# A change to a kernel

A Trainium2 kernel in raw Bass. Each change is traced through the code before it is run; then its result is given, and at the end why.

## The inputs

From the reference program:

~~~python
kernel_name = 'mk_recurrent_d1_jaxref_r8_0f5f28'
~~~

The reference program's inputs, by name, type and shape:

~~~text
L0_attn_hidden_states: float32 [2, 1024, 512]
L0_attn_Wqkv: float32 [1536, 512]
L0_attn_q_ln_w: float32 [512]
L0_attn_q_ln_b: float32 [512]
L0_attn_k_ln_w: float32 [512]
L0_attn_k_ln_b: float32 [512]
L0_attn_Wout: float32 [512, 512]
L0_ffn_gate_w: int32 [512, 1792]
L0_ffn_gate_z: int32 [4, 1792]
L0_ffn_gate_s: float32 [4, 1792]
L0_ffn_up_w: int32 [512, 1792]
L0_ffn_up_z: int32 [4, 1792]
L0_ffn_up_s: float32 [4, 1792]
L0_ffn_down_w: int32 [1792, 512]
L0_ffn_down_z: int32 [14, 512]
L0_ffn_down_s: float32 [14, 512]
~~~

## The kernel

This version passes the check below. Parts that the changes do not touch are left out, as marked.

~~~python
from contextlib import ExitStack
import concourse.bass as bass
from concourse import mybir
F32 = mybir.dt.float32
F32R = mybir.dt.float32r
BF16 = mybir.dt.bfloat16
I32 = mybir.dt.int32
ALU = mybir.AluOpType
ACT = mybir.ActivationFunctionType
AX = mybir.AxisListType
P = 128
BATCH, SEQ, D = 2, 1024, 512
HEADS, HD = 32, 16
INNER = 1792
TOK = BATCH * SEQ
TILES = TOK // P
KT = D // P
IT = INNER // P
GH = 4
GROUPS = HEADS // GH
NG = BATCH * GROUPS
QT = SEQ // P
VW = HD + 1
JOBS = 12
HALF = INNER // 2
NHALF = 2 * JOBS
CLIP = 8.0
EPS = 1e-5
SCALE = HD ** -0.5
# ... lines 30 to 35 stand in the diff
    vscr = nc.dram_tensor("vscr", [BATCH, QT, P, GROUPS, GH * VW], F32).ap()
    x_t = x.rearrange("b (t p) d -> (b t) p d", p=P)
    out_t = out.rearrange("b (t p) d -> (b t) p d", p=P)
    with ExitStack() as ctx:
        def sem(name):
            return ctx.enter_context(nc.semaphore(name))
        def sb_in(c):
            return lambda name, shape, dt: c.enter_context(nc.sbuf_tensor(name, shape, dt))
        sb = sb_in(ctx)
        bank = [ctx.enter_context(nc.psum_tensor(f"bank{n}", [P, 512], F32)) for n in range(4)]
        pair = [ctx.enter_context(nc.psum_tensor(f"pair{n}", [P, 2, 512], F32)) for n in range(2)]
        wo_hi = sb("wo_hi", [P, KT, D], F32R)
        wo_lo = sb("wo_lo", [P, KT, D], F32R)
        ident = sb("ident", [P, P], F32)
        identb = sb("identb", [P, P], BF16)
# ... lines 51 to 56 left out
        mx1 = sb("mx1", [P, 2, GH, 4], F32)
        s_sb = sb("s_sb", [P, 4, 512], F32)
        xin_c = sb("xin_c", [P, 4, D], F32)
        oin_v = sb("oin_v", [P, QT * GH * VW], F32)
# ... lines 61 to 65 left out
        with ExitStack() as ca:
# ... lines 67 to 72 left out
            lnt = sa("lnt", [P, 2, D], F32)
            res = sa("res", [P, 2, D], F32)
            parts = [None, sa("parts1", [P, 2, KT, 3, 2 * P], BF16)]
            vst = sa("vst", [P, 2, HEADS, VW], F32)
            qk = sa("qk", [P, 2, D], F32)
            parts[0] = sa("parts0", [P, 2, KT, 3, 2 * P], BF16)
            xn = sa("xn", [P, D], F32)
# ... lines 80 to 85 left out
            mvq = sa("mvq", [P, 2, 2], F32)
            vex = sa("vex", [P, 3], F32)
# ... lines 88 to 94 stand in the diff
            pr = [sbb(f"pr{n}", [P, GH, 512], F32) for n in range(3)]
            ot = sbb("ot", [P, 512], F32)
            zst = sbb("zst", [P, HALF], F32)
            sst = sbb("sst", [P, HALF], F32)
# ... lines 99 to 106 left out
            rec = sbb("rec", [P, 2, 4, GH], F32)
        with ExitStack() as cc:
# ... lines 109 to 122 stand in the diff
        LOADS = (16 * 15, 16 * 14)
        def load_v(sp, i, s):
            sp.dma_start(vs[s][:, :, :], vscr[i // GROUPS, :, :, i % GROUPS, :].rearrange("t p w -> p t w"))\
              .then_inc(stk_in[s][0], 16)
        def load(sp, i, s, b, values=True):
            cols = slice(b * 512, (b + 1) * 512)
            p0 = (i % 2) * 64
            for r, both in enumerate(((0, 0), (1, 0), (2, 0), (0, 1), (1, 1), (0, 2))):
                rows = slice(r * HD, (r + 1) * HD)
                src = stk[:, bass.ds(i // GROUPS, 1), bass.ds(p0, 64), bass.ds((i % GROUPS) // 2, 1), :, :]
                for a, dst in enumerate((qs[s][rows, b, :, :], ks[s][rows, :, cols])):
                    part = src[a].rearrange("a (j c) k w s -> w c (a j) (k s)", j=GH)[both[a]]
                    sp.dma_start(dst, part[:, :, cols]).then_inc(stk_in[s][b], 16)
# ... lines 136 to 142 left out
        m_full, m_free, mx1_done, tri_done = sem("m_full"), sem("m_free"), sem("mx1_done"), sem("tri_done")
# ... lines 144 to 192 left out
        def take(dve, pc, b, n):
            qt, j, k0, w = pc
            src = b[:, 0:w]
            dst = mx0[:, j, qt:qt + 1] if qt < 4 else mx1[:, k0 // 512, j, qt - 4:qt - 3]
# ... lines 197 to 208 left out
        def over_halves(dve, n):
            dve.wait_ge(m_free, n)
            dve.tensor_tensor(mx1[:, 0, :, :], mx1[:, 0, :, :], mx1[:, 1, :, :], ALU.max).then_inc(mx1_done, 1)
        raw_in, x_in = [sem(f"raw_in{kt}") for kt in range(KT)], [sem(f"x_in{u}") for u in range(2)]
        cst_in, wo_in = sem("cst_in"), sem("wo_in")
        sraw_in, sgu_ps, sgu_done = sem("sraw_in"), sem("sgu_ps"), sem("sgu_done")
        wo_hi_done, wo_lo_done = sem("wo_hi_done"), sem("wo_lo_done")
        setup_done = sem("setup_done")
        whi_done, wlo_done = sem("whi_done"), sem("wlo_done")
        x_stat, x_mv, x_var, x_rstd, xn_done = sem("x_stat"), sem("x_mv"), sem("x_var"), sem("x_rstd"), sem("xn_done")
        xt_ps, xhi_done, xlo_done = sem("xt_ps"), sem("xhi_done"), sem("xlo_done")
        proj_v, proj_q, proj_k = sem("proj_v"), sem("proj_q"), sem("proj_k")
        v_copy, v_clip, v_out = sem("v_copy"), sem("v_clip"), [sem(f"v_out{u}") for u in range(2)]
        qk_clip, qk_stat, qk_mv = sem("qk_clip"), sem("qk_stat"), sem("qk_mv")
        qk_var, qk_rstd, qk_ln = sem("qk_var"), sem("qk_rstd"), sem("qk_ln")
        qk_ps, aff_done, part_h, part_r, part_m, part_l, part_out = (
            sem("qk_ps"), sem("aff_done"), sem("part_h"), sem("part_r"), sem("part_m"), sem("part_l"),
            [sem(f"part_out{n}") for n in range(2)])
        mask_in = sem("mask_in")
        s_full = [sem(f"s_full{n}") for n in range(2)]
# ... lines 229 to 235 stand in the diff
        b_t = [pair[0][:, n, :] for n in range(2)]
        b_a = [pair[1][:, n, :] for n in range(2)]
        A_COUNTS = {8: (0, 2, 0), 9: (0, 2, 0), 11: (2, 2, 2), 12: (2, 2, 2), 13: (2, 2, 3), 14: (2, 2, 3), 15: (2, 2, 2, 2, 2)}
        a_plan, n_first = {}, 0
        for t, counts in A_COUNTS.items():
            for place, count in enumerate(counts):
                a_plan[t, place] = list(range(n_first, n_first + count))
                n_first += count
        assert n_first == PREP
        FIRST_EARLY, LAST_EARLY = HEAD // 2, HEAD // 2 + len(EARLY) - 1
        def wo_parts(t):
            return {2: (0, 1), 3: (2, 3)}.get(t, ())
        def residual(dve, t, a):
# ... lines 249 to 252 left out
            dve.tensor_tensor(res[:, a, :].rearrange("p (k s) -> p k s", k=KT), lnt[:, a, :].rearrange("p (k s) -> p k s", k=KT),
                              parts[s][:, a, :, 0, u * P:(u + 1) * P], ALU.subtract).then_inc(part_r, 1)
        def low(pool, t, a):
            s, u = t // 2 % 2, t % 2
            pool.wait_ge(part_m, 2 * t + a + 1)
            pool.tensor_tensor(parts[s][:, a, :, 2, u * P:(u + 1) * P], res[:, a, :].rearrange("p (k s) -> p k s", k=KT),
                               parts[s][:, a, :, 1, u * P:(u + 1) * P], ALU.subtract).then_inc(part_l, 1)
# ... lines 260 to 267 left out
        def store_parts(sp, c):
            sp.wait_ge(part_l, 4 * c + 4)
            for a in range(2):
                dst = stk[a, c // 4, :, :, :, (c % 4) * 2 * P:(c % 4 + 1) * 2 * P]
# ... lines 272 to 298 left out
        with nc.Block() as block:
# ... lines 300 to 447 left out
            def _(dve):
# ... lines 449 to 479 left out
                def norm(t, a):
                    dve.wait_ge(qk_mv, 2 * t + a + 1)
                    dve.wait_ge(qk_rstd, 2 * t + a + 1)
                    dve.tensor_scalar(qk[:, a, :], qk[:, a, :], mvq[:, a, 0:1], rsq[:, a:a + 1],
                                      ALU.subtract, ALU.mult).then_inc(qk_ln, 1)
# ... lines 485 to 543 left out
            def _(pe):
                def x_trans(t):
# ... lines 546 to 548 left out
                    for kt in range(KT):
                        mm = pe.transpose(b_xt[:, kt * P:(kt + 1) * P], xn[:, kt * P:(kt + 1) * P], ident[:, :])
                    mm.then_inc(xt_ps, 1)
                def project(t, n):
# ... lines 553 to 556 left out
                    cols = slice(n * D, (n + 1) * D)
                    for kt in range(KT):
                        if t < 1:
                            pe.wait_ge(wlo_done, 2 * kt + (1 if n == 2 else 2))
                        for i, (l, r) in enumerate(((xt_lo, wq_hi), (xt_hi, wq_lo), (xt_hi, wq_hi))):
                            mm = pe.matmul(b[:, :], l[:, t % 2, kt, :], r[:, kt, cols],
                                           start=(kt == 0 and i == 0), stop=(kt == KT - 1 and i == 2))
                    mm.then_inc(done, 1)
                def qk_trans(t):
                    for a in range(2):
# ... lines 567 to 571 left out
                        for kt in range(KT):
                            mm = pe.transpose(b_t[a][:, kt * P:(kt + 1) * P], qk[:, a, kt * P:(kt + 1) * P], ident[:, :])
# ... lines 574 to 583 left out
                for t in range(TILES):
# ... lines 585 to 588 left out
                    if t == 0:
                        pe.wait_ge(sraw_in, 32)
                        pe.transpose(b_t[1][:, 0:SGU + LNC], sraw[:, :], ident[:, :]).then_inc(sgu_ps, 1)
# ... lines 592 to 601 left out
                t = TILES - 1
# ... lines 603 to 605 left out
                pe.wait_ge(xlo_done, TILES)
                trans_d(pe, 0, b_xt, s_full[0])
                project(t, 2)
                maxima(t, 4)
                pe.wait_ge(stk_in[0][0], LOADS[0])
# ... lines 611 to 621 stand in the diff
        PV0 = 3
        def full(i, e, p, last):
# ... lines 624 to 626 left out
        def groups(body):
            for i in range(NG):
                body(i, i % 2, i // 2, None if i < NG - 2 else i == NG - 1)
        with nc.Block() as block:
            @block.sync
            def _(sp):
                def half_job(ip, n):
                    jj = half_of(ip, n)
# ... lines 635 to 643 stand in the diff
                store_parts(sp, LAST)
                for n in range(2):
                    sp.wait_ge(v_out[n], 8 * TILES)
                pairs_stored(sp, LAST + 1)
                def body(i, s, ip, last):
                    if s == 1:
                        half_job(ip, 2)
                    if not last:
                        half_job(*((ip, 1), (ip + 1, 0))[s])
                    else:
# ... lines 654 to 659 stand in the diff
                        sp.wait_ge(pv_done, PV0 + NSTEP * i + NSTEP)
                        load(sp, i + 2, s, 0)
                groups(body)
            @block.gpsimd
            def _(pool):
# ... lines 665 to 679 stand in the diff
                    pool.wait_ge(part_r, 2 * t + a + 1)
                    pool.tensor_copy(parts[1][:, a, :, 1, half], res[:, a, :].rearrange("p (k s) -> p k s", k=KT)).then_inc(part_m, 1)
                    low(pool, t, a)
                def body(i, s, ip, last):
                    pool.wait_ge(m_free, base(i) + at(LATE[-1], last) + 1)
                    pool.wait_ge(s_full[0], USES[0] * i + 1)
                    chain(pool, mx0[:, :, :], 2 * i + 1)
                    job(ip, (0, 2)[s])
                    if not last:
                        pool.wait_ge(mx1_done, i + 2)
                        pool.wait_ge(m_full, base(i) + at("D0", last) + 1)
                        chain(pool, mx1[:, 0, :, :], 2 * i + 2)
                    if s == 0:
                        job(ip, 1)
                groups(body)
            @block.scalar
            def _(act):
                def exps(i, e, p, last):
# ... lines 698 to 700 left out
                    act.activation(pr[e % 3][:, 2 * p:2 * p + 2, 0:w], pair[p][:, :, 0:w], ACT.Exp, scale=SCALE)\
                       .then_inc(exp_done, 1)
                def copy_o(i, k):
# ... lines 704 to 712 stand in the diff
                        if e == JOB_AT:
                            convert(ip, (0, 2)[s])
                        if e == D0_AT + 2:
                            act.wait_ge(m_free, base(i) + at("D0", last) + 1)
                            send_d(act, s, 0, d0_in)
                        if e == D1_AT + 1 and not last:
                            send_d1(act, 1 - s, full_d1(i), i + 2, pair[0][:, 0, :])
                        if e == FIRST + 1:
                            copy_o(i, 0)
                        exps(i, e, 0, last)
                        exps(i, e, 1, last)
                    if D1_AT == NSTEP - 1 and not last:
                        send_d1(act, 1 - s, full_d1(i), i + 2, pair[0][:, 0, :])
                    copy_o(i, 1)
                    if s == 0:
                        convert(ip, 1)
                groups(body)
            @block.vector
            def _(dve):
                def normalise(i, k, last):
# ... lines 733 to 739 left out
                    dst = o_sb[:, bass.ds(i // GROUPS, 1), 4 * qb:4 * qb + 4, bass.ds((i % GROUPS) * GH * HD, GH * HD)]\
# ... lines 741 to 761 left out
                def body(i, s, ip, last):
                    for h in range(PLACES):
                        ring(i, plan[h], last)
                    ring(i, tail, last)
                groups(body)
            @block.tensor
            def _(pe):
# ... lines 769 to 785 left out
                def second(i, s, e, p):
                    qb, kt, c0 = STEPS[e]
                    for jj in range(2):
                        j = 2 * p + jj
                        mm = pe.matmul(pair[p][:, jj, 0:512 - c0], ks[s][0:ROWS, j, kt * P:(kt + 1) * P],
                                       qs[s][0:ROWS, qb, j, c0:512], start=True, stop=not diag[e])
                    if diag[e]:
                        for jj in range(2):
                            mm = pe.matmul(pair[p][:, jj, 0:P], identb[:, :], behind[:, :], start=False, stop=True)
                    mm.then_inc(s_full[p], 1)
                def pv(i, s, e):
# ... lines 797 to 800 left out
                    for j in range(GH):
                        mm = pe.matmul(b_o[32 * j:32 * j + VW, c0:512], vs[s][:, kt, j * VW:(j + 1) * VW],
# ... lines 803 to 805 left out
                def trans_o(i, k, to):
                    pe.wait_ge(ot_done, EXTRA + 2 * i + k + 1)
                    for t in range(4):
                        mm = pe.transpose(to[:, t * P:(t + 1) * P], ot[:, t * P:(t + 1) * P], ident[:, :])
# ... lines 810 to 812 left out
                def body(i, s, ip, last):
                    for e in range(NSTEP):
                        if e == 0:
                            pe.wait_ge(d1_in, 16 * i + 16)
                        if e == FIRST:
                            pe.wait_ge(d0_in, 16 * i + 16)
                        slot0_free(i, e, last)
                        second(i, s, e, 0)
                        for h in range(3 * e, 3 * e + 3):
                            if h == 3 * e + 1:
                                if e > 0:
                                    pe.wait_ge(exp_done, 2 * NSTEP * i + 2 * e)
                                second(i, s, e, 1)
                            if h == 3 * e + 2 and e > 0:
                                pv(i, s, e - 1)
                            for half in (0, 1):
                                if not last and (EARLY[LATER_KEYS], EARLY[0])[half] in plan[h]:
                                    pe.wait_ge(stk_in[1 - s][half], LOADS[half] * (ip + 1 + s))
                            ring(i, s, plan[h], last)
                        if e == NSTEP - 1:
                            ring(i, s, tail[:BEFORE], last)
                        if e == D1_AT and not last:
                            pe.wait_ge(exp_done, 2 * NSTEP * i + 2 * e + 1)
                            trans_d(pe, 2 * i + 2, pair[0][:, 0, :], s_full[0])
                    pv(i, s, NSTEP - 1)
                    ring(i, s, tail[BEFORE:], last)
                groups(body)
        def w_col(n, k, it):
            at = (n * KT + k) * INNER + it * P
            return w_gu[:, at:at + P]
# ... lines 843 to 931 stand in the diff
                    act.wait_ge(ev_add, (NJ - 2) * (IT * b + it) + NJ - 3)
# ... lines 933 to 980 stand in the diff
                    dve.wait_ge(o_hi, 4 * b + u + 1)
                    dve.tensor_tensor(of_lo[u % 2][:, :], y[u][:, :], of_hi[u % 2][:, :].bitcast(F32), ALU.subtract).then_inc(o_lo, 1)
                def lo_x(b, u):
                    dve.wait_ge(xc_h, 4 * b + u + 1)
# ... lines 985 to 994 stand in the diff
                    if k == 1:
                        dve.wait_ge(ev_first, 2 * (IT * b + it) + n + 1)
                    else:
                        dve.wait_ge(ev_add, (NJ - 2) * (IT * b + it) + j - 3)
                    a = acc[n][it % 2][:, :]
                    dve.scalar_tensor_tensor(out=a, in0=GB[j % 4], scalar=scale_of(n, k, it), in1=a, op0=ALU.mult, op1=ALU.add)\
                       .then_inc(ev_add, 1)
                def gate(b, it):
                    dve.wait_ge(silu_done, IT * b + it + 1)
# ... lines 1004 to 1035 stand in the diff
                    mm.then_inc(o_tr, 1)
                def trans_x(b, u):
                    pe.wait_ge(xuse_d, 4 * b + u + 1)
                    if b > 0:
                        pe.wait_ge(ev_add, (NJ - 2) * IT * b + u - 3)
# ... lines 1041 to 1055 stand in the diff
                    for j in (2 * pair_of, 2 * pair_of + 1):
                        n, k = j % 2, j // 2
                        if j < 4:
                            if it > 0:
                                pe.wait_ge(ev_add, (NJ - 2) * (IT * b + it - 1) + j + 3)
                            elif j == 0:
                                pe.wait_ge(xc_l, 4 * b + 4)
                        elif j < 6:
                            pe.wait_ge(ev_first, 2 * (IT * b + it) + j - 3)
                        else:
                            pe.wait_ge(ev_add, (NJ - 2) * (IT * b + it) + j - 5)
                        w = w_col(n, k, it)
                        pe.matmul(GB[j % 4], w, xc_lo[:, k, :], start=True, stop=False)
# ... lines 1069 to 1128 stand in the diff
        return (np.ascontiguousarray(a, np.float32).view(np.uint32) >> 16).astype(np.uint16)
    def bf(a):
# ... lines 1131 to 1187 left out
~~~

## The check

Each version is built for the chip and then run in the instruction-level simulator with its race detector on. The run must end, and the outputs must be finite and agree with the reference within bounds. A version can fail by a data race, a semaphore race, a deadlock, NaN or inf, wrong values, a read of memory that it has not written, or a refusal by the build. The simulator fills memory that was never written with NaN and refuses most reads of bytes that still belong to an earlier tile.

## Change 1, to the kernel above

~~~diff
--- before.py
+++ after.py
@@ -30,6 +30,7 @@
 ROWS_MAX = 108
 ROWS = 111
 SGU = 2 * KT * IT
+DN = KT * IT
 LNC = 4 * KT
 def build(nc, x, wproj, lnw, w_all, z_all, s_all, ident_in, identb_in, tri_in, behind_in, qrows, krows, out):
     stk = nc.dram_tensor("stk", [2, BATCH, P, KT, 3, SEQ], BF16).ap()
@@ -88,7 +89,7 @@
             rsq = sa("rsq", [P, 2], F32)
             mhalf = sa("mhalf", [P, 1], F32)
         w_gu = sb("w_gu", [P, 2 * KT * INNER], F32R)
-        w_d = sb("w_d", [P, KT * INNER], F32)
+        w_d = sb("w_d", [P, KT * INNER], F32R)
         o_sb = sb("o_sb", [P, BATCH, QT, D], F32)
         with ExitStack() as cb:
             sbb = sb_in(cb)
@@ -109,14 +110,14 @@
             sc = sb_in(cc)
             xc_hi = sc("xc_hi", [P, KT, 512], F32R)
             xc_lo = sc("xc_lo", [P, KT, 512], F32R)
-            wd_hi = [sc(f"wd_hi{n}", [P, 512], F32R) for n in range(2)]
-            wd_lo = [sc(f"wd_lo{n}", [P, 512], F32R) for n in range(2)]
+            yt = [sc(f"yt{n}", [P, 512], F32) for n in range(KT)]
             acc = [[sc("gate0", [P, 512], F32), sc("gate1", [P, 512], F32)], [sc("up0", [P, 512], F32), sg0]]
             h_hi = [sc(f"h_hi{n}", [P, 512], F32R) for n in range(3)]
             h_lo = [sc(f"h_lo{n}", [P, 512], F32R) for n in range(3)]
             xnc = [sc(f"xnc{n}", [P, D], F32) for n in range(2)]
             with ExitStack() as c1:
                 xnc += [sb_in(c1)(f"xnc{n}", [P, D], F32) for n in (2, 3)]
+                tmp = [oin_v[:, 0:512]] + [sb_in(c1)(f"tmp{n}", [P, 512], F32)[:, :] for n in (1, 2)]
             with ExitStack() as c2:
                 of_hi, of_lo = zip(*[[sb_in(c2)(f"{name}{n}", [P, 512], F32R) for name in ("of_hi", "of_lo")] for n in (0, 1)])
         stk_in = [[sem(f"stk_in{n}_{b}") for b in range(2)] for n in range(2)]
@@ -229,7 +230,8 @@
         exp_done, pv_done = sem("exp_done"), sem("pv_done")
         d_chain, d_copied, d0_in, d1_in = sem("d_chain"), sem("d_copied"), sem("d0_in"), sem("d1_in")
         ot_done, rec_done, o_clear = sem("ot_done"), sem("rec_done"), sem("o_clear")
-        z_in, z_conv, z_sub, w_ready = sem("z_in"), sem("z_conv"), sem("z_sub"), sem("w_ready")
+        z_in, z_conv, w_ready = sem("z_in"), sem("z_conv"), sem("w_ready")
+        sdn_in = sem("sdn_in")
         LAST = TILES // 2 - 1
         W_COLS = slice(2 * D, 3 * D), slice(0, 2 * D)
         b_xt, b_v, b_q, b_k = (bank[n] for n in range(4))
@@ -611,11 +613,11 @@
         xc_in, xuse_d, xuse_p = [sem(f"xc_in{n}") for n in range(4)], sem("xuse_d"), sem("xuse_p")
         def load_x(sp, b, u):
             sp.dma_start(xin_c[:, u, :], x_t[4 * b + u]).then_inc(xc_in[u], 16)
-        Z_IN = (32, 64, 112)
+        Z_IN = (32, 64, 96)
         def half_of(ip, n):
             return (2 * ip, 2 * ip + 1, 2 * NHALF // 3 + ip)[n]
         def w_half(ip, n):
-            return w_d[:, bass.ds(ip * HALF, HALF)] if n == 2 else sst[:, :]
+            return w_d[:, ip * HALF:(ip + 1) * HALF] if n == 2 else w_gu[:, (2 * ip + n) * HALF:(2 * ip + n + 1) * HALF]
         USES = (NSTEP + 1, NSTEP)
         D1_USE = D1_AT + 1
         EXTRA = 1
@@ -635,9 +637,7 @@
                     if 3 * ip + n > 0:
                         sp.wait_ge(w_ready, 3 * ip + n)
                     sp.dma_start(zst[:, :].bitcast(I32), z_all[bass.ds(jj, 1), :].to_broadcast([P, HALF])).then_inc(z_in, 16)
-                    if n == 2:
-                        sp.dma_start(sst[:, :], s_all[bass.ds(jj, 1), :].to_broadcast([P, HALF])).then_inc(z_in, 16)
-                    sp.dma_start(w_half(ip, n).bitcast(I32), w_all[bass.ds(jj, 1)].rearrange("a p c -> (a p) c"))\
+                    sp.dma_start(sst[:, :].bitcast(I32), w_all[bass.ds(jj, 1)].rearrange("a p c -> (a p) c"))\
                       .then_inc(z_in, 16)
                 store_v(sp, TILES - 1)
                 half_job(0, 0)
@@ -654,6 +654,7 @@
                         sp.wait_ge(pv_done, PV0 + NSTEP * i)
                         for u in range(4):
                             load_x(sp, 0, u)
+                        sp.dma_start(oin_v[0:DN, 0:P], s_all[4 * KT:, :].rearrange("h (i p) -> (h i) p", p=P)).then_inc(sdn_in, 16)
                     if last is None:
                         sp.wait_ge(pv_done, PV0 + NSTEP * i + FIRST)
                         load(sp, i + 2, s, 1)
@@ -665,15 +666,8 @@
                 pool.sem_inc(ot_done, EXTRA)
                 pool.sem_inc(pv_done, PV0)
                 def job(ip, n):
-                    w = w_half(ip, n)
                     pool.wait_ge(z_conv, 3 * ip + n + 1)
-                    if n < 2:
-                        pool.tensor_tensor(w_gu[:, bass.ds(half_of(ip, n) * HALF, HALF)], w, zst[:, :], ALU.subtract)\
-                            .then_inc(w_ready, 1)
-                        return
-                    pool.tensor_tensor(w, w, zst[:, :], ALU.subtract).then_inc(z_sub, 1)
-                    pool.wait_ge(z_sub, ip + 1)
-                    pool.tensor_tensor(w, w, sst[:, :], ALU.mult).then_inc(w_ready, 1)
+                    pool.tensor_tensor(w_half(ip, n), sst[:, :], zst[:, :], ALU.subtract).then_inc(w_ready, 1)
                 clip_v(pool, TILES - 1)
                 t, half = TILES - 1, slice(P, 2 * P)
                 for a in range(2):
@@ -704,9 +698,8 @@
                     act.wait_ge(pv_done, PV0 + NSTEP * i + (FIRST, NSTEP)[k])
                     act.activation(ot[:, :], b_o[:, :], ACT.Copy).then_inc(ot_done, 1)
                 def convert(ip, n):
-                    w = w_half(ip, n)
                     act.wait_ge(z_in, Z_IN[2] * ip + Z_IN[n])
-                    act.activation(w, w.bitcast(I32), ACT.Copy)
+                    act.activation(sst[:, :], sst[:, :].bitcast(I32), ACT.Copy)
                     act.activation(zst[:, :], zst[:, :].bitcast(I32), ACT.Copy).then_inc(z_conv, 1)
                 def body(i, s, ip, last):
                     for e in range(NSTEP):
@@ -843,89 +836,127 @@
         def scale_of(n, k, it):
             at = (n * KT + k) * IT + it
             return sgu[:, at:at + 1]
-        def w_down(it):
-            return w_d[:, it * D:(it + 1) * D]
+        def w_down(it, t):
+            return w_d[:, it * D + t * P:it * D + (t + 1) * P]
+        def scale_down(it, t):
+            n = it * KT + t
+            return sdn[n // 32][:, n % 32:n % 32 + 1]
+        FIRST_DOWN, BY_COPY, BY_VECTOR = "first", "copy", "vector"
+        def reader(it, t):
+            if it == 0:
+                return FIRST_DOWN
+            return BY_VECTOR if it == IT - 1 or t == 3 or (t == 2 and it % 2 == 1) else BY_COPY
+        def count(kinds, b, it, t):
+            per = [(m, u) for m in range(IT) for u in range(KT) if reader(m, u) in kinds]
+            return b * len(per) + per.index((it, t)) + 1
+        LAST_COPY = [(m, u) for m in range(IT) for u in range(KT) if reader(m, u) == BY_COPY][-1]
         o_tr, o_hi, o_lo, s_proj, s_cp = sem("o_tr"), sem("o_hi"), sem("o_lo"), sem("s_proj"), sem("s_cp")
         xc_tr, xc_h, xc_l = sem("xc_tr"), sem("xc_h"), sem("xc_l")
-        wd_high, wd_low = sem("wd_high"), sem("wd_low")
         ev_first, ev_add = sem("ev_first"), sem("ev_add")
-        gu_done, silu_done, h_mul, hh_done, hl_done, down_done = (
-            sem("gu_done"), sem("silu_done"), sem("h_mul"), sem("hh_done"), sem("hl_done"), sem("down_done"))
-        y_sum, y_silu, y_mul, y_add = sem("y_sum"), sem("y_silu"), sem("y_mul"), sem("y_add")
+        gu_done, silu_done, h_mul, hh_done, hl_done = sem("gu_done"), sem("silu_done"), sem("h_mul"), sem("hh_done"), sem("hl_done")
+        sdn_ps, sdn_done = sem("sdn_ps"), sem("sdn_done")
+        dn_done, dn_copy, dn_vec, dn_pool = sem("dn_done"), sem("dn_copy"), sem("dn_vec"), sem("dn_pool")
+        y_tr, y_silu, y_mul, y_add = sem("y_tr"), sem("y_silu"), sem("y_mul"), sem("y_add")
         o_stored = [sem(f"o_stored{n}") for n in range(4)]
+        sdn = oin_v[:, 512:544], mx1[:, :, :, :].rearrange("p a j t -> p (a j t)")
         y = bank
         NB = TOK // 512
-        C_P, C_YS, C_HL, C_ST, C_D, C_YM = 4, 4, 2, 16, 3, 4
         GB = [pair[n // 2][:, n % 2, :] for n in range(4)]
         NJ = 2 * KT
-        def blocks(body):
-            for b in range(NB):
-                body(b, b == NB - 1)
+        def bank_read(eng, b, it, t):
+            if reader(it, t) == BY_VECTOR:
+                eng.wait_ge(dn_vec, count((BY_VECTOR,), b, it, t))
+            else:
+                eng.wait_ge(dn_copy, count((FIRST_DOWN, BY_COPY), b, it, t))
+        def summed(eng, b, it, t):
+            if reader(it, t) == BY_VECTOR:
+                eng.wait_ge(dn_vec, count((BY_VECTOR,), b, it, t))
+            elif reader(it, t) == BY_COPY:
+                eng.wait_ge(dn_pool, count((BY_COPY,), b, it, t))
+            else:
+                eng.wait_ge(dn_copy, count((FIRST_DOWN, BY_COPY), b, it, t))
         with nc.Block() as block:
             @block.sync
             def _(sp):
-                def slot_used(b, u):
-                    sp.wait_ge(xuse_p, 4 * b + u + 1)
-                    sp.wait_ge(xuse_d, 4 * b + u + 1)
-                def body(b, last):
+                def store(b, u):
+                    if b == NB - 1 and u % 2:
+                        sp.wait_ge(y_add, u // 2 + 1)
+                    else:
+                        sp.wait_ge(xuse_p, 4 * b + (u // 2 if b == NB - 1 else u) + 1)
+                    sp.dma_start(out_t[4 * b + u], s_sb[:, u, :]).then_inc(o_stored[u], 16)
+                for b in range(NB):
+                    if b > 0:
+                        for u in range(4):
+                            store(b - 1, u)
+                    last = b == NB - 1
                     for u in range(4):
-                        slot_used(b, u)
+                        if b > 0:
+                            sp.wait_ge(xuse_p, 4 * (b - 1) + u + 1)
+                        sp.wait_ge(xuse_d, 4 * b + u + 1)
                         load_x(sp, b if last else b + 1, u)
                     if not last:
                         for u in range(4):
                             sp.wait_ge(xuse_d, 4 * b + u + 5)
                             load_x(sp, b, u)
-                    for u in range(4):
-                        if last:
-                            sp.wait_ge(*((y_add, u // 2 + 1) if u % 2 else (xuse_p, C_P + 4 * b + u // 2 + 1)))
-                        else:
-                            sp.wait_ge(xuse_p, C_P + 4 * b + u + 1)
-                        sp.dma_start(out_t[4 * b + u], s_sb[:, u, :]).then_inc(o_stored[u], 16)
-                blocks(body)
+                for u in range(4):
+                    store(NB - 1, u)
                 for n in range(4):
-                    sp.wait_ge(o_stored[n], C_ST + 4 * TILES)
+                    sp.wait_ge(o_stored[n], 16 * NB)
             @block.gpsimd
             def _(pool):
-                for s_, n in ((xuse_p, C_P), (y_silu, C_YS), (hl_done, C_HL),
-                              (down_done, C_D), (y_mul, C_YM),
-                              *((o_stored[n], C_ST) for n in range(4))):
-                    pool.sem_inc(s_, n)
                 def h_low(b, it):
                     pool.wait_ge(hh_done, IT * b + it + 1)
                     pool.tensor_tensor(h_lo[it % 3][:, :], acc[0][it % 2][:, :], h_hi[it % 3][:, :].bitcast(F32), ALU.subtract)\
                         .then_inc(hl_done, 1)
-                def w_low(b, it):
-                    pool.wait_ge(wd_high, IT * b + it + 1)
-                    pool.tensor_tensor(wd_lo[it % 2][:, :], w_down(it), wd_hi[it % 2][:, :].bitcast(F32), ALU.subtract)\
-                        .then_inc(wd_low, 1)
-                def body(b, last):
-                    for it in range(IT):
-                        h_low(b, it)
-                        w_low(b, it)
-                    for u in range(4):
-                        if last and u % 2:
-                            continue
-                        pool.wait_ge(y_mul, C_YM + 4 * b + u + 1)
-                        pool.wait_ge(y_mul, 4 * b + u + 1)
-                        pool.wait_ge(xc_in[u], 32 * b + (32 if last else 48))
-                        pool.tensor_tensor(s_sb[:, u, :], s_sb[:, u, :], xin_c[:, u, :], ALU.add).then_inc(xuse_p, 1)
-                blocks(body)
+                def add_down(b, it, t):
+                    if reader(it, t) != BY_COPY:
+                        return
+                    n = count((BY_COPY,), b, it, t) - 1
+                    pool.wait_ge(dn_copy, count((FIRST_DOWN, BY_COPY), b, it, t))
+                    summed(pool, b, it - 1, t)
+                    pool.tensor_tensor(yt[t][:, :], yt[t][:, :], tmp[n % 3], ALU.add).then_inc(dn_pool, 1)
+                def add_x(b, u):
+                    last = b == NB - 1
+                    if last and u % 2:
+                        return
+                    pool.wait_ge(y_mul, 4 * b + u + 1)
+                    pool.wait_ge(xc_in[u], 32 * b + (32 if last else 48))
+                    pool.tensor_tensor(s_sb[:, u, :], s_sb[:, u, :], xin_c[:, u, :], ALU.add).then_inc(xuse_p, 1)
+                for b in range(NB):
+                    for it in range(1, IT + 1):
+                        if it == 1 and b > 0:
+                            add_x(b - 1, 0)
+                            add_x(b - 1, 1)
+                        if it >= 4:
+                            add_down(b, it - 2, 0)
+                        h_low(b, it - 1)
+                        if it == 1 and b > 0:
+                            add_x(b - 1, 2)
+                            add_x(b - 1, 3)
+                        for m, t in {3: ((1, 0), (1, 1), (1, 2))}.get(it, ((it - 2, 1), (it - 2, 2)) if it > 3 else ()):
+                            add_down(b, m, t)
+                for u in range(4):
+                    add_x(NB - 1, u)
             @block.scalar
             def _(act):
                 def copy(dst, src):
                     return act.activation(dst, src, ACT.Copy)
                 def hi_o(b, u):
                     act.wait_ge(o_tr, 4 * b + u + 1)
+                    if b > 0 and u % 2:
+                        act.wait_ge(dn_pool, count((BY_COPY,), b - 1, *LAST_COPY))
                     copy(of_hi[u % 2][:, :], y[u][:, :]).then_inc(o_hi, 1)
                 def hi_x(b, u):
                     act.wait_ge(xc_tr, 4 * b + u + 1)
                     copy(xc_hi[:, :, u * P:(u + 1) * P], pair[u // 2][:, u % 2, :].rearrange("p (k c) -> p k c", k=KT)).then_inc(xc_h, 1)
                 def copy_s(b, u):
                     act.wait_ge(s_proj, 4 * b + u + 1)
-                    act.wait_ge(o_stored[u], 16 * b + 16)
+                    if b > 0:
+                        act.wait_ge(o_stored[u], 16 * b)
                     copy(s_sb[:, u, :], y[u][:, :]).then_inc(s_cp, 1)
                 def first(b, it, n):
-                    act.wait_ge(hl_done, IT * b + it + 1)
+                    if b > 0 or it > 1:
+                        act.wait_ge(hl_done, IT * b + it - 1)
                     act.wait_ge(gu_done, IT * NJ * b + NJ * it + n + 1)
                     act.activation(acc[n][it % 2][:, :], GB[n], ACT.Copy, scale=scale_of(n, 0, it)).then_inc(ev_first, 1)
                 def silu(b, it):
@@ -933,48 +964,84 @@
                     act.activation(acc[0][it % 2][:, :], acc[0][it % 2][:, :], ACT.Silu).then_inc(silu_done, 1)
                 def h_high(b, it):
                     act.wait_ge(h_mul, IT * b + it + 1)
-                    act.wait_ge(down_done, C_D + IT * b + it - 2)
+                    if b > 0 or it > 2:
+                        act.wait_ge(dn_done, KT * (IT * b + it - 2))
                     copy(h_hi[it % 3][:, :], acc[0][it % 2][:, :]).then_inc(hh_done, 1)
-                def w_high(b, it):
-                    act.wait_ge(down_done, C_D + IT * b + it - 1)
-                    copy(wd_hi[it % 2][:, :], w_down(it)).then_inc(wd_high, 1)
+                def copy_down(b, it, t):
+                    if reader(it, t) == BY_VECTOR:
+                        return
+                    act.wait_ge(dn_done, KT * (IT * b + it) + t + 1)
+                    if it == 0:
+                        dst = yt[t][:, :]
+                        if b > 0:
+                            act.wait_ge(y_tr, 4 * b)
+                    else:
+                        n = count((BY_COPY,), b, it, t) - 1
+                        dst = tmp[n % 3]
+                        if n > 2:
+                            act.wait_ge(dn_pool, n - 2)
+                    act.activation(dst, y[t][:, :], ACT.Copy, scale=scale_down(it, t)).then_inc(dn_copy, 1)
+                def silu_y(b, u):
+                    act.wait_ge(y_tr, 4 * b + u + 1)
+                    act.activation(y[u][:, :], y[u][:, :], ACT.Silu).then_inc(y_silu, 1)
                 for u in range(4):
                     hi_x(0, u)
-                def body(b, last):
+                act.wait_ge(sdn_ps, 1)
+                copy(sdn[0], y[0][:, 0:32]).then_inc(sdn_done, 1)
+                copy(sdn[1][:, 0:DN - 32], y[0][:, 32:DN]).then_inc(sdn_done, 1)
+                act.wait_ge(sdn_done, 2)
+                for b in range(NB):
                     for it in range(IT + 1):
-                        if it > 0:
+                        if it < IT:
+                            first(b, it, 0)
+                            first(b, it, 1)
+                        if it == 0:
+                            if b > 0:
+                                for u in range(4):
+                                    silu_y(b - 1, u)
+                            continue
+                        if it == 1:
+                            hi_o(b, 0)
+                            silu(b, 0)
+                            hi_o(b, 1)
+                            h_high(b, 0)
+                        elif it == 2:
+                            hi_o(b, 2)
+                            silu(b, 1)
+                            hi_o(b, 3)
+                            copy_s(b, 0)
+                            copy_s(b, 1)
+                            h_high(b, 1)
+                            copy_s(b, 2)
+                            copy_s(b, 3)
+                        elif it == 3:
+                            silu(b, 2)
+                            copy_down(b, 0, 0)
+                            copy_down(b, 0, 1)
+                            h_high(b, 2)
+                            copy_down(b, 0, 2)
+                            copy_down(b, 0, 3)
+                            for t in range(KT):
+                                copy_down(b, 1, t)
+                        else:
                             silu(b, it - 1)
-                        if 1 <= it <= 2:
-                            copy_s(b, 2 * it - 2)
-                        if it < IT:
-                            for n in range(2):
-                                first(b, it, n)
-                        if it < 2:
-                            hi_o(b, 2 * it)
-                        if it == 0:
-                            hi_o(b, 1)
-                        else:
+                            copy_down(b, it - 2, 0)
                             h_high(b, it - 1)
-                            if it <= 2:
-                                copy_s(b, 2 * it - 1)
-                            if it == 1:
-                                hi_o(b, 3)
-                            w_high(b, it - 1)
-                    if not last:
+                            for t in range(1, KT):
+                                copy_down(b, it - 2, t)
+                    if b < NB - 1:
                         for u in range(4):
                             hi_x(b + 1, u)
-                    for u in range(4):
-                        if u < 3:
-                            act.wait_ge(y_sum, 3 * b + u + 1)
-                        else:
-                            act.wait_ge(down_done, C_D + IT * b + IT)
-                        act.activation(y[u][:, :], y[u][:, :], ACT.Silu).then_inc(y_silu, 1)
-                blocks(body)
+                for u in range(4):
+                    silu_y(NB - 1, u)
             @block.vector
             def _(dve):
                 def norm(b, u, loaded):
                     t = 4 * b + u
                     dve.wait_ge(xc_in[u], loaded)
+                    if b > 0 and u >= 2:
+                        dve.wait_ge(s_proj, 4 * b)
+                        dve.wait_ge(dn_done, KT * (IT * (b - 1) + 1))
                     dve.tensor_scalar(xnc[u][:, :], xin_c[:, u, :], xmean[:, t:t + 1], xrstd[:, t:t + 1],
                                       ALU.subtract, ALU.mult).then_inc(xuse_d, 1)
                 def lo_o(b, u):
@@ -985,10 +1052,6 @@
                     cols = slice(u * P, (u + 1) * P)
                     dve.tensor_tensor(xc_lo[:, :, cols], pair[u // 2][:, u % 2, :].rearrange("p (k c) -> p k c", k=KT),
                                       xc_hi[:, :, cols].bitcast(F32), ALU.subtract).then_inc(xc_l, 1)
-                for u in range(4):
-                    norm(0, u, 16)
-                for u in range(4):
-                    lo_x(0, u)
                 def add(b, it, j):
                     n, k = j % 2, j // 2
                     dve.wait_ge(gu_done, IT * NJ * b + NJ * it + j + 1)
@@ -1004,32 +1067,69 @@
                     dve.wait_ge(ev_add, (NJ - 2) * (IT * b + it + 1))
                     a = acc[0][it % 2][:, :]
                     dve.tensor_tensor(a, a, acc[1][it % 2][:, :], ALU.mult).then_inc(h_mul, 1)
-                def body(b, last):
+                def sum_down(b, it):
+                    for t in range(KT):
+                        if reader(it, t) == BY_VECTOR:
+                            dve.wait_ge(dn_done, KT * (IT * b + it) + t + 1)
+                            summed(dve, b, it - 1, t)
+                            dve.scalar_tensor_tensor(out=yt[t][:, :], in0=y[t][:, :], scalar=scale_down(it, t), in1=yt[t][:, :],
+                                                     op0=ALU.mult, op1=ALU.add).then_inc(dn_vec, 1)
+                def mul_y(b, u):
+                    dve.wait_ge(y_silu, 4 * b + u + 1)
+                    dve.tensor_tensor(s_sb[:, u, :], y[u][:, :], s_sb[:, u, :], ALU.mult).then_inc(y_mul, 1)
+                for u in range(4):
+                    norm(0, u, 16)
+                for u in range(4):
+                    lo_x(0, u)
+                dve.wait_ge(sdn_done, 2)
+                for b in range(NB):
                     for it in range(IT):
+                        add(b, it, 2)
+                        add(b, it, 3)
+                        if it == 1:
+                            lo_o(b, 0)
+                        elif it == 2:
+                            lo_o(b, 2)
+                        elif it >= 4:
+                            sum_down(b, it - 3)
                         if it > 0:
                             gate(b, it - 1)
-                        for j in range(2, NJ):
-                            add(b, it, j)
-                            if it < 2 and j in (3, 5):
-                                lo_o(b, 2 * it + (j - 3) // 2)
-                        if not last and it >= IT - 4:
+                        if it in (1, 2):
+                            lo_o(b, 2 * it - 1)
+                        if it == 1 and b > 0:
+                            mul_y(b - 1, 2)
+                        add(b, it, 4)
+                        add(b, it, 5)
+                        if it == 1 and b > 0:
+                            mul_y(b - 1, 3)
+                        add(b, it, 6)
+                        add(b, it, 7)
+                        if it == 0 and b > 0:
+                            mul_y(b - 1, 0)
+                            mul_y(b - 1, 1)
+                        if b < NB - 1 and it >= IT - 4:
                             norm(b + 1, it - IT + 4, 32 * b + 32)
+                    sum_down(b, IT - 3)
                     gate(b, IT - 1)
-                    if not last:
+                    sum_down(b, IT - 2)
+                    if b < NB - 1:
                         for u in range(4):
                             lo_x(b + 1, u)
-                    for u in range(4):
-                        dve.wait_ge(y_silu, C_YS + 4 * b + u + 1)
-                        dve.tensor_tensor(s_sb[:, u, :], y[u][:, :], s_sb[:, u, :], ALU.mult).then_inc(y_mul, 1)
-                        if last and u % 2:
-                            dve.wait_ge(y_mul, C_YM + 4 * b + u + 1)
-                            dve.wait_ge(xc_in[u], 32 * b + 32)
-                            dve.tensor_tensor(s_sb[:, u, :], s_sb[:, u, :], xin_c[:, u, :], ALU.add).then_inc(y_add, 1)
-                blocks(body)
+                    sum_down(b, IT - 1)
+                b = NB - 1
+                for u in range(4):
+                    mul_y(b, u)
+                    if u % 2:
+                        dve.wait_ge(y_mul, 4 * b + u + 1)
+                        dve.wait_ge(xc_in[u], 32 * b + 32)
+                        dve.tensor_tensor(s_sb[:, u, :], s_sb[:, u, :], xin_c[:, u, :], ALU.add).then_inc(y_add, 1)
             @block.tensor
             def _(pe):
                 def trans_o(b, u):
-                    pe.wait_ge(y_mul, 4 * b + u + 1)
+                    if b > 0:
+                        pe.wait_ge(y_mul, 4 * (b - 1) + u + 1)
+                    elif u == 0:
+                        pe.wait_ge(sdn_done, 2)
                     t = 4 * b + u
                     for k in range(KT):
                         mm = pe.transpose(y[u][:, k * P:(k + 1) * P], o_sb[:, t // QT, t % QT, k * P:(k + 1) * P], ident[:, :])
@@ -1041,15 +1141,21 @@
                     for k in range(KT):
                         mm = pe.transpose(GB[u][:, k * P:(k + 1) * P], xnc[u][:, k * P:(k + 1) * P], ident[:, :])
                     mm.then_inc(xc_tr, 1)
-                def terms(l_hi, l_lo, r_hi, r_lo):
-                    return (l_lo, r_hi), (l_hi, r_lo), (l_hi, r_hi)
+                def trans_y(b, u):
+                    if u == 0:
+                        for t in range(KT):
+                            summed(pe, b, IT - 1, t)
+                    for t in range(KT):
+                        mm = pe.transpose(y[u][:, t * P:(t + 1) * P], yt[t][:, u * P:(u + 1) * P], ident[:, :])
+                    mm.then_inc(y_tr, 1)
                 def s_project(b, u, half):
                     if half == 0:
                         pe.wait_ge(o_lo, 4 * b + u + 1)
+                    hi, lo = of_hi[u % 2], of_lo[u % 2]
                     for k in (2 * half, 2 * half + 1):
                         cols = slice(k * P, (k + 1) * P)
-                        for n, (l, r) in enumerate(terms(of_hi[u % 2][:, cols], of_lo[u % 2][:, cols], wo_hi[:, k, :], wo_lo[:, k, :])):
-                            mm = pe.matmul(y[u][:, :], l, r, start=(k == 0 and n == 0), stop=(k == KT - 1 and n == 2))
+                        for n, (l, r) in enumerate(((lo, wo_hi), (hi, wo_lo), (hi, wo_hi))):
+                            mm = pe.matmul(y[u][:, :], l[:, cols], r[:, k, :], start=(k == 0 and n == 0), stop=(k == KT - 1 and n == 2))
                     if half == 1:
                         mm.then_inc(s_proj, 1)
                 def gate_up(b, it, pair_of):
@@ -1069,60 +1175,73 @@
                         pe.matmul(GB[j % 4], w, xc_hi[:, k, :], start=False, stop=True).then_inc(gu_done, 1)
                 def down(b, it, t):
                     if t == 0:
-                        pe.wait_ge(wd_low, IT * b + it + 1)
-                        pe.wait_ge(hl_done, C_HL + IT * b + it + 1)
+                        pe.wait_ge(hl_done, IT * b + it + 1)
                     if it == 0:
                         pe.wait_ge(s_cp, 4 * b + t + 1)
-                    cols = slice(t * P, (t + 1) * P)
-                    for n, (l, r) in enumerate(terms(h_hi[it % 3][:, cols], h_lo[it % 3][:, cols], wd_hi[it % 2][:, :], wd_lo[it % 2][:, :])):
-                        mm = pe.matmul(y[t][:, :], l, r, start=(it == 0 and n == 0), stop=(it == IT - 1 and n == 2))
-                    if it == IT - 1 and t < 3:
-                        mm.then_inc(y_sum, 1)
-                    if t == 3:
-                        mm.then_inc(down_done, 1)
+                    else:
+                        bank_read(pe, b, it - 1, t)
+                    pe.matmul(y[t][:, :], w_down(it, t), h_lo[it % 3][:, :], start=True, stop=False)
+                    pe.matmul(y[t][:, :], w_down(it, t), h_hi[it % 3][:, :], start=False, stop=True).then_inc(dn_done, 1)
                 for u in range(4):
                     trans_x(0, u)
-                def body(b, last):
+                pe.wait_ge(sdn_in, 16)
+                pe.transpose(y[0][:, 0:DN], oin_v[0:DN, 0:P], ident[0:DN, 0:DN]).then_inc(sdn_ps, 1)
+                for b in range(NB):
                     gate_up(b, 0, 0)
+                    gate_up(b, 0, 1)
+                    gate_up(b, 0, 2)
+                    if b > 0:
+                        trans_y(b - 1, 0)
+                        trans_y(b - 1, 1)
+                    gate_up(b, 0, 3)
+                    if b > 0:
+                        trans_y(b - 1, 2)
+                        trans_y(b - 1, 3)
+                    gate_up(b, 1, 0)
+                    gate_up(b, 1, 1)
                     trans_o(b, 0)
-                    gate_up(b, 0, 1)
                     trans_o(b, 1)
-                    gate_up(b, 0, 2)
+                    gate_up(b, 1, 2)
                     s_project(b, 0, 0)
-                    gate_up(b, 0, 3)
                     s_project(b, 0, 1)
-                    gate_up(b, 1, 0)
+                    gate_up(b, 1, 3)
+                    s_project(b, 1, 0)
+                    s_project(b, 1, 1)
                     trans_o(b, 2)
-                    s_project(b, 1, 0)
-                    gate_up(b, 1, 1)
-                    s_project(b, 1, 1)
-                    gate_up(b, 1, 2)
+                    gate_up(b, 2, 0)
                     trans_o(b, 3)
                     s_project(b, 2, 0)
-                    gate_up(b, 1, 3)
+                    gate_up(b, 2, 1)
                     s_project(b, 2, 1)
-                    gate_up(b, 2, 0)
+                    gate_up(b, 2, 2)
                     s_project(b, 3, 0)
-                    gate_up(b, 2, 1)
+                    gate_up(b, 2, 3)
                     s_project(b, 3, 1)
-                    gate_up(b, 2, 2)
                     down(b, 0, 0)
                     down(b, 0, 1)
-                    gate_up(b, 2, 3)
+                    gate_up(b, 3, 0)
                     down(b, 0, 2)
                     down(b, 0, 3)
-                    for it in range(3, IT):
+                    gate_up(b, 3, 1)
+                    down(b, 1, 0)
+                    down(b, 1, 1)
+                    gate_up(b, 3, 2)
+                    down(b, 1, 2)
+                    down(b, 1, 3)
+                    gate_up(b, 3, 3)
+                    for it in range(4, IT):
                         for t in range(4):
                             gate_up(b, it, t)
                             down(b, it - 2, t)
                     for t in range(4):
                         down(b, IT - 2, t)
-                    if not last:
+                    if b < NB - 1:
                         for u in range(4):
                             trans_x(b + 1, u)
                     for t in range(4):
                         down(b, IT - 1, t)
-                blocks(body)
+                for u in range(4):
+                    trans_y(NB - 1, u)
 def _constants():
     import numpy as np
     def bits(a):
~~~

### Trace

1. Hunks in order.
- Constant `DN = KT * IT` = 56.
- `w_d` goes from F32 to F32R.
- `wd_hi`/`wd_lo` (4 x 2 KiB) are replaced by `yt[0..3]`; `tmp = [oin_v[:, 0:512], tmp1, tmp2]`, the last two in scope c1.
- `z_sub` is dropped, `sdn_in` added.
- `Z_IN[2]` goes from 112 to 96; `w_half` returns static slices of `w_d`/`w_gu`.
- `half_job` always loads weights into `sst`; the scale DMA goes.
- In the last attention group a DMA writes `oin_v[0:56, 0:128]`.
- Pool `job` becomes one subtract; `convert` works on `sst`.
- MLP phase: down projection per (it, t) into `y[t]`, scaled into `yt`, transposed back by `trans_y`; new semaphores `dn_*`, `sdn_*`, `y_tr`; `sdn` aliases `oin_v[:, 512:544]` and `mx1`; the pre-increments are removed.

2. Weight jobs. Each job issues two DMAs, 32 per job and 96 per `ip`, which agrees with `Z_IN`. The next DMA into `zst`/`sst` waits `w_ready >= 3*ip+n`, raised by the Pool subtract that reads both. `convert` waits on the full count, with only one job in flight. Closed.

3. Shapes. `oin_v` has 8*4*17 = 544 columns, so `512:544` fits; `mx1` flattens to 32 columns, and `sdn[1][:, 0:24]` fits. `s_all` has 24 half rows; `4*KT:` leaves 8 rows of 896, giving 56 rows of 128. Row n is chunk `it*4+t`, matching `w_down(it,t)` at `it*512 + t*128`. The transpose gives `y[0][:, 0:56]`. The other users of `oin_v` in attention are left out, so the DMA under `pv_done` cannot be checked against them.

4. Space. `yt` equals the removed buffers. c1 now holds four 2 KiB tiles: xnc2, xnc3, tmp1, tmp2. c2 holds four as well: of_hi0, of_lo0, of_hi1, of_lo1, by comprehension order. No growth. Both scopes open at the same point, so the pairs sharing bytes are xnc2/of_hi0, xnc3/of_lo0, tmp1/of_hi1, tmp2/of_lo1.

5. Is the tmp/of alias ordered? `hi_o` for odd u waits `dn_pool` at the last copy of block b-1, so Pool has read every tmp. `lo_o(b,1)` follows through `o_hi`. Going the other way, the first tmp writes in block b belong to `copy_down(b,1,t)`. These wait `dn_done` of `down(b,1,t)`, which PE issues after `s_project(b,3,1)`. The Trainium skill page on PSUM states that matmuls complete in program order. For xnc2/3, `norm` waits `s_proj >= 4b`, and `hi_o(b,0)` follows `o_tr`, which comes after `trans_x(b,*)` on PE. Each name is written before its read in every round. Closed.

6. `tmp[0]` overlaps the staged scales in `oin_v[0:56,0:128]`. The PE transpose reading them precedes every `down`, and the first write of `tmp[0]` waits `dn_done`. Closed.

7. Counts of readers per block. it=0 has 4 FIRST. it=13 has 4 VECTOR. For it=1..12, t=0,1 are COPY, t=2 is COPY for even it, t=3 is VECTOR. That gives 30 copies, and `LAST_COPY` = (12,2). ACT loops `it` to 14, copying `it-2` up to 12; it=3 covers 0 and 1. Pool covers (1,0),(1,1) at it=3, then (it-2, 0..2) for it=4..14. DVE covers `sum_down` 1..10 in the loop, then 11, 12, 13. All three orders are ascending, as `count` assumes. The tmp ring: copy n waits `dn_pool >= n-2`, which means add n-3 is done. With 30 a multiple of 3, the ring lines up across blocks.

8. Bank `y[t]`, block b.
- `trans_o(b,u)` waits `y_mul >= 4(b-1)+u+1`; for b=0,u=0 it waits `sdn_done >= 2`.
- `s_project` waits `o_lo`, and `copy_s` waits `s_proj`.
- `down(b,0,t)` waits `s_cp`; later downs call `bank_read(it-1)`.
- `trans_y(b,0)` waits `summed(13,t)` for all t, which frees all four banks.
- `silu_y` waits `y_tr`, and `mul_y` waits `y_silu`.
- The two `sdn` copies from `y[0]` are both on ACT.
No two engines share a bank unguarded.

9. `yt`. `copy_down(b,0,t)` waits `y_tr >= 4b`. Each add waits `summed(it-1)`, whichever engine did it. For t=2: it=1 is DVE after `dn_copy`, it=2 is Pool after `dn_vec`, it=3 is DVE after `dn_pool`. ACT waits `sdn_done >= 2` before using the scales, and so does DVE.

10. Removed pre-increments. `first`: the old wait `IT*b+it+1` with offset 2 equals the new `IT*b+it-1`. `h_high(b,it)` overwrites `h_hi[it%3]`, last read by `down(it-3,*)`, complete at `4*(IT*b+it-2)`, which matches. Across blocks: at b=1, it=0, slot 0 was last read at it=12; at it=1, slot 1 was last read by it=13 of block 0, needing `dn_done >= 56`. The wait is 4*(14+1-2) = 52. Does this fall short? `h_high(1,1)` also waits `h_mul >= 16`; `gate(1,1)` follows `ev_add` and `gu_done` of `gate_up(1,1,*)`, which PE issues after `down(0,13,*)`. Closed transitively. `h_low` follows `hh_done`.

11. `s_sb` and `xin_c`. `copy_s(b,u)` waits `o_stored >= 16b`. `mul_y(b,u)` reads `s_sb` after `copy_s` through the chain `s_cp`, down, `y_tr`, `y_silu`. Loads on slot u: 16 first, then for b=0 load x(1) (32) and reload x(0) (48); `add_x(0)` waits 48. For b=1, load x(2) waits `xuse_p >= u+1` and makes 64, which `norm(2)` waits for (32+32). For b=3 the last load makes 128, against 96+32. In the last block, stores wait `xuse_p` 13 and 14 and `y_add` 1 and 2, which match.

12. Cycle check at a block head. PE `trans_y(b-1,0)` needs `sum_down(13)`, issued before DVE's `add(b,0,2)`. `gate_up(b,0,3)` needs `ev_add` of adds 2 and 3, which is free. `gate_up(b,1,0)` needs adds 4 and 5 of it=0, which come before `mul_y` 0 and 1. `silu_y` needs all of `trans_y`, issued before `gate_up(b,1,0)`. `trans_o(b,2)` needs `mul_y(b-1,2)`, which follows `gate(b,0)` and `lo_o(b,1)`. ACT's `hi_o(b,1)` needs `dn_pool` of the previous block only. `silu(b,0)` needs it=0 adds only. `trans_o(b,3)` follows `gate_up(b,2,0)`, whose adds 4 and 5 of it=1 precede `mul_y(3)`, itself unblocked.

13. Cycle check at it=2 and in steady state. `lo_o(b,2)` follows `add(b,2,3)`, which needs `gate_up(b,2,1)`. PE issues `s_project(b,2,0)`, waiting `o_lo >= 4b+3`, before `gate_up(b,2,1)`. By `pair_of`, `gate_up(b,2,0)` covers j=0,1 only, and j=2,3 belong to `gate_up(b,2,1)`. The PE order is `gate_up(b,2,0)`, `trans_o(b,3)`, `s_project(b,2,0)`, `gate_up(b,2,1)`. At b=0, `s_project(0,2,0)` waits `o_lo >= 3`, raised by `lo_o(0,2)`. DVE at it=2 first runs `add(0,2,2)`, waiting `gu_done >= 16+3 = 19`, which only `gate_up(0,2,1)` raises. PE waits on DVE and DVE waits on PE.

14. The same test at it=1: `lo_o(b,0)` follows adds 2 and 3, and `gate_up(b,1,1)` precedes `s_project(b,0,0)`, so no cycle. Only `lo_o` raises `o_lo` in the printed lines, so it stands at 2 when PE reaches `s_project(0,2,0)`.

15. Weighing. The cycle in step 13 is certain on every schedule, in block 0. The unchecked places are the attention use of `oin_v` and the F32R handling of `w_d`, where no printed line shows a fault. The forecast is a deadlock: PE at `o_lo >= 3`, DVE at `gu_done >= 19`.

Verdict before the run: it deadlocks (chance of passing: 3 in 100).

### Result

The version deadlocked.

~~~text
DeadlockException: Deadlock detected!
simulate(): machine quiescent with 45 timeline(s) still parked — deadlock:
  core 0 I-11247: parked on SemWait { wait: SyncWait { sync_type: semaphore, id: 173, ant_name: Some("xuse_d"), wait_mode: sem_ge_imm, wait_value: Some(5), wait_reg: None }, receive_overhead_ns: 0 }
  core 0 I-11347: parked on SemWait { wait: SyncWait { sync_type: semaphore, id: 188, ant_name: Some("hh_done"), wait_mode: sem_ge_imm, wait_value: Some(2), wait_reg: None }, receive_overhead_ns: 35 }
  core 0 I-11905: parked on SemWait { wait: SyncWait { sync_type: semaphore, id: 187, ant_name: Some("h_mul"), wait_mode: sem_ge_imm, wait_value: Some(2), wait_reg: None }, receive_overhead_ns: 8 }
  core 0 I-13083: parked on SemWait { wait: SyncWait { sync_type: semaphore, id: 185, ant_name: Some("gu_done"), wait_mode: sem_ge_imm, wait_value: Some(19), wait_reg: None }, receive_overhead_ns: 11 }
  core 0 I-14728: parked on SemWait { wait: SyncWait { sync_type: semaphore, id: 177, ant_name: Some("o_lo"), wait_mode: sem_ge_imm, wait_value: Some(3), wait_reg: None }, receive_overhead_ns: 29 }
[cut]
~~~

## Trying a fix

Step 13 of the trace already found this cycle. In the message, I-14728 is TensorE in `s_project(0, 2, 0)` at `o_lo` 3, and I-13083 is VectorE in `add(0, 2, 2)` at `gu_done` 19. The `h_mul`, `hh_done` and `xuse_d` parks follow from these two. The list is cut.

~~~diff
--- before.py
+++ after.py
@@ -1211,6 +1211,6 @@
                     gate_up(b, 2, 0)
                     trans_o(b, 3)
+                    gate_up(b, 2, 1)
                     s_project(b, 2, 0)
-                    gate_up(b, 2, 1)
                     s_project(b, 2, 1)
                     gate_up(b, 2, 2)
~~~

`gate_up(b, 2, 1)` needs only `ev_add` of adds 6 and 7 at `it` 1, so it raises `gu_done` to 19 and 20; both adds finish and `lo_o(b, 2)` frees `s_project(b, 2, 0)`. `lo_o(b, 3)` still precedes what `s_project(b, 3, 0)` needs. No count or buffer changes, and later rounds traced free of cycles. What remains is a hidden fault in the `oin_v` use during attention, resting on left-out lines, or in the F32R `w_d`. Chance of passing: 85 in 100.

The patched version passed the check.

The run confirms that the swap ends the deadlock and that no second fault shows in the checked run; the patched version was not run on a chip. The try's sentence on `lo_o(b, 3)` is worded wrongly: `lo_o(b, 3)` is itself what `s_project(b, 3, 0)` waits for, and VectorE reaches it at `it` 2 before adds 4 and 5, needing from `gate_up(b, 2, ...)` only the pairs 0 and 1, which PE issues earlier. The patch cures the fault: the order of waits itself changes and no wait is loosened. It gives up only having `s_project(b, 2, 0)` ahead of `gate_up(b, 2, 1)` on PE. The pass covers the forecast's open points, `oin_v` and F32R `w_d`, but no run tested them alone.

## Why change 1 failed

The rule comes from the code: an engine stops at a wait until the count is raised, so everything behind it in that stream stays unissued.

Before the change, `lo_o(b, 2)` ran at `it` 1 after adds 2 and 3. Their products came from `gate_up(b, 1, 1)`, which PE issued before `s_project(b, 2, 0)`. The change moved `lo_o(b, 2)` to `it` 2 but left the projection ahead of `gate_up(b, 2, 1)`.

A chip would hang too (not run): the Trainium skill page "Debugging Trainium Hangs" names unsatisfiable semaphore waits as a cause of hangs.

The trace in hindsight. Step 13 decided it, and its two waits are the ones on which the run parked. Recounted: 30 copies per block, last copy (12,2), 52 against 56, loads 16/32/48/64/128.

Step 4's byte pairing was inferred from scope order, and steps 5 and 10 rest on it or on transitive chains. Step 3 left the attention users of `oin_v` open, as those lines are left out. The patched version keeps that DMA, F32R `w_d` and the aliases unchanged, so the checker accepts them; on a chip, not run. Step 14's claim about `o_lo` covered printed lines only; the message agrees. No second fault was named, and none showed.

To carry over. When a change re-interleaves hand-ordered engine streams, take each wait of one engine on another's result and check, with real counts, that every wait the second engine meets before producing it can be met without work that stands behind the first engine's wait, whether directly or through a third engine. Here the first engine was PE and the second DVE.
